# A change to a kernel

A Trainium2 kernel in raw Bass. Each change is traced through the code before it is run; then its result is given, and at the end why.

## The inputs

From the reference program:

~~~python
kernel_name = 'mk_dlrm_tower_d1_rec_r8_3a2b06'
~~~

The reference program's inputs, by name, type and shape:

~~~text
r_dense_features: float32 [512, 128]
ids: int32 [512, 26]
tbl_0: float32 [1000, 128]
tbl_1: float32 [12500, 128]
tbl_2: float32 [1250, 128]
tbl_3: float32 [1000, 128]
tbl_4: float32 [12500, 128]
tbl_5: float32 [1250, 128]
tbl_6: float32 [1000, 128]
tbl_7: float32 [125000, 128]
tbl_8: float32 [12500, 128]
tbl_9: float32 [1250, 128]
tbl_10: float32 [1250, 128]
tbl_11: float32 [1250, 128]
tbl_12: float32 [1250, 128]
tbl_13: float32 [12500, 128]
tbl_14: float32 [1250, 128]
tbl_15: float32 [1250, 128]
tbl_16: float32 [12500, 128]
tbl_17: float32 [12500, 128]
tbl_18: float32 [1000, 128]
tbl_19: float32 [1250, 128]
tbl_20: float32 [12500, 128]
tbl_21: float32 [1000, 128]
tbl_22: float32 [1250, 128]
tbl_23: float32 [12500, 128]
tbl_24: float32 [1000, 128]
tbl_25: float32 [1250, 128]
W_top1: float32 [607, 512]
b_top1: float32 [512]
W_top2: float32 [512, 256]
b_top2: float32 [256]
W_top3: float32 [256, 1]
~~~

## The kernel

This version passes the check below.

~~~python
import numpy as np
import concourse.bass as bass
from concourse import mybir
from contextlib import ExitStack
FP32 = mybir.dt.float32
FP32R = mybir.dt.float32r
BF16 = mybir.dt.bfloat16
INT32 = mybir.dt.int32
UINT32 = mybir.dt.uint32
ACT = mybir.ActivationFunctionType
ALU = mybir.AluOpType
P = 128
B = 512
D = 128
TABLE_ROWS = [1000, 12500, 1250, 1000, 12500, 1250, 1000, 125000, 12500, 1250, 1250, 1250, 1250,
              12500, 1250, 1250, 12500, 12500, 1000, 1250, 12500, 1000, 1250, 12500, 1000, 1250]
TABLES = len(TABLE_ROWS)
N = TABLES + 1
NPAD = 32
H1, H2 = 512, 256
F1, F2 = H1 // P, H2 // P
PAIRS = N * (N - 1) // 2
TILES = B // P
QUADS = P // NPAD
LOOKUP_FROM = [0, 0, 0, 0, 0, 0, 2, 2]
LOOKUPS = len(LOOKUP_FROM)
EARLY_LOOKUPS = LOOKUP_FROM.count(0)
BY_SIZE = sorted(range(TABLES), key=lambda f: TABLE_ROWS[f])
LOOKED_UP = BY_SIZE[:LOOKUPS]
GATHERED = sorted(BY_SIZE[LOOKUPS:])
SLOT_FEATURES = [f + 1 for f in LOOKED_UP] + [0] + [f + 1 for f in GATHERED]
DENSE_SLOT = LOOKUPS
FILL = 4
HALF = (N - 1) // 2
VECS = HALF + 1
VEC_SLOTS = -(-VECS // QUADS)
def gathered_slots(tile):
    return range(sum(first <= tile for first in LOOKUP_FROM), N)
def turn_fills(tile):
    slots = gathered_slots(tile)
    n = -(-len(slots) // FILL)
    return [range(max(slots.start, N - FILL * (n - k)), N - FILL * (n - k - 1)) for k in range(n)]
GATHERS = [(tile, slot) for tile in range(TILES) for slot in gathered_slots(tile) if slot != DENSE_SLOT]
GROUPS = P // QUADS
BANK = 512
GRAM_BANKS = 3
TURN_BANKS = 3
EARLY_TURNS = [2, 2, 2]
ROUND_GROUPS = [[16, 16], [16, 16], [16, 16], [16, 8, 8]]
FIRST_ROUND = [sum(len(rounds) for rounds in ROUND_GROUPS[:tile]) for tile in range(TILES + 1)]
def round_groups(tile, r):
    start = sum(ROUND_GROUPS[tile][:r])
    return range(start, start + ROUND_GROUPS[tile][r])
CHUNKS = [-(-TABLE_ROWS[f] // P) for f in LOOKED_UP]
CHUNKS_MAX = max(CHUNKS)
CHUNK_BASE = [sum(CHUNKS[:u]) for u in range(LOOKUPS + 1)]
TABLE_BUFS = 3
ONEHOT_MAX = max(n * (B - first * P) for n, first in zip(CHUNKS, LOOKUP_FROM))
WARM = [4, 4, 4, 4, 6, 2, 6]
WARM_UPS = 24
ACT_QUADS = 1
ACT_CHUNKS = 1
def dve_chunks(u):
    n = CHUNKS[u] - ACT_CHUNKS
    return [range(0, n // 2), range(n // 2, n)]
def chunk_rows(u, c):
    full = CHUNKS[u] - 1
    return P if c < full else TABLE_ROWS[LOOKED_UP[u]] - full * P
def chunk_row_ids():
    p = np.arange(P)
    columns = [p * (CHUNKS[u] - 1) + c if c < CHUNKS[u] - 1 else p + P * c
               for u in range(LOOKUPS) for c in range(CHUNKS[u])]
    return np.stack(columns, axis=1).astype(np.float32)
def pair_row(a, b):
    a, b = min(a, b), max(a, b)
    return D + a * N - a * (a + 1) // 2 + (b - a - 1)
def interaction_rows():
    rows = np.full((P, VEC_SLOTS), D + PAIRS + D)
    for t in range(VECS):
        for m in range(N):
            n = t if t < HALF and t < m <= t + HALF else t + HALF
            if m != n and m != t and (t < HALF or m < HALF):
                rows[(t % QUADS) * NPAD + m, t // QUADS] = pair_row(SLOT_FEATURES[n], SLOT_FEATURES[m])
    return rows
def schedule():
    steps = [("prepare", 0), ("prepare", 1)]
    def turns(tile, first, last):
        steps.extend(("turn", tile, k) for k in range(len(turn_fills(tile)))[first:last])
    for k in range(max(EARLY_LOOKUPS, len(turn_fills(0)))):
        if k < EARLY_LOOKUPS:
            steps.append(("lookup", k))
            if k + 2 < EARLY_LOOKUPS:
                steps.append(("prepare", k + 2))
        turns(0, k, k + 1)
    late = list(range(EARLY_LOOKUPS, LOOKUPS))
    steps += [("prepare", u) for u in late[:1]]
    def late_lookup():
        if late:
            u = late.pop(0)
            steps.append(("lookup", u))
            if late:
                steps.append(("prepare", u + 1))
    def grams(tile, first, last):
        steps.extend(("gram", tile, r) for r in range(len(ROUND_GROUPS[tile]))[first:last])
    def warm(count):
        steps.append(("warm", sum(kind == "gram" for kind, *_ in steps), count))
    warm(WARM[0])
    grams(0, 0, 1)
    turns(1, 0, 1)
    grams(0, 1, None)
    turns(1, 1, 2)
    warm(WARM[6])
    steps.append(("last_place", 0))
    late_lookup()
    turns(1, 2, None)
    for tile in range(1, TILES - 1):
        late_lookup()
        warm(WARM[1])
        grams(tile, 0, 1)
        turns(tile + 1, 0, 1)
        steps += [("layer1", tile - 1), ("relu1", tile - 1)]
        turns(tile + 1, 1, 2)
        grams(tile, 1, None)
        steps += [("last_place", tile), ("layer2", tile - 1)]
        turns(tile + 1, 2, 3)
        steps.append(("relu2", tile - 1))
        late_lookup()
        if tile == TILES - 2:
            warm(WARM[2])
            steps += [("layer1", tile), ("relu1", tile)]
        turns(tile + 1, 3, 4)
        steps += [("layer3", tile - 1), ("copy_y", tile - 1)]
        turns(tile + 1, 4, None)
    tile = TILES - 1
    warm(WARM[3])
    grams(tile, 0, 1)
    steps += [("layer2", tile - 1), ("relu2", tile - 1)]
    grams(tile, 1, 2)
    steps += [("layer3", tile - 1), ("copy_y", tile - 1)]
    grams(tile, 2, None)
    warm(WARM[4])
    steps += [("last_place", tile), ("layer1", tile), ("relu1", tile)]
    warm(WARM[5])
    steps += [("layer2", tile), ("relu2", tile), ("layer3", tile), ("copy_y", tile)]
    return steps
def dlrm_tower(nc, dense, ids, lookup_ids, row_ids, tables, w1_pairs, w1_dense, w2, w3, b1, b2,
               ident, low_mask, out):
    ctx = ExitStack()
    with ctx:
        def sb(name, shape, dt=FP32):
            return ctx.enter_context(nc.sbuf_tensor(name, shape, dt))
        def pb(name, shape):
            return ctx.enter_context(nc.psum_tensor(name, shape, FP32))
        def sem(name):
            return ctx.enter_context(nc.semaphore(name))
        ids_sb = sb("ids_sb", [P, TILES, TABLES], INT32)
        dense_sb = sb("dense_sb", [P, TILES, D])
        rows_sb = sb("rows_sb", [P, len(GATHERS), D])
        table_sb = sb("table_sb", [P, TABLE_BUFS, CHUNKS_MAX, D])
        lookup_ids_sb = sb("lookup_ids_sb", [P, TABLE_BUFS, B], INT32)
        high_sb = sb("high_sb", [P, 2, CHUNKS_MAX, D], FP32R)
        low_sb = sb("low_sb", [P, 2, CHUNKS_MAX, D], FP32R)
        row_ids_sb = sb("row_ids_sb", [P, CHUNK_BASE[LOOKUPS]])
        onehot_sb = sb("onehot_sb", [P, 2, ONEHOT_MAX], FP32R)
        zeros_sb = sb("zeros_sb", [P, BANK], BF16)
        ident_sb = sb("ident_sb", [P, P])
        mask_sb = sb("mask_sb", [P, HALF], INT32)
        w1p_sb = sb("w1p_sb", [P, VEC_SLOTS, H1])
        w1d_sb = sb("w1d_sb", [P, 2, H1])
        w2_sb = sb("w2_sb", [P, F1, H2])
        w3_sb = sb("w3_sb", [P, F2])
        b1_sb = sb("b1_sb", [P, F1])
        b2_sb = sb("b2_sb", [P, F2])
        feats = sb("feats", [P, B, NPAD])
        vecs = sb("vecs", [P, 2, VECS, GROUPS])
        pairs = sb("pairs", [P, VEC_SLOTS, 2, P])
        h1_sb = sb("h1_sb", [P, F1, P])
        h2_sb = sb("h2_sb", [P, F2, P])
        y_sb = table_sb[0:1, 0, 0:B // D, :].rearrange("p c d -> p (c d)")
        turn_ps = [pb(f"turn_ps{i}", [P, FILL, P]) for i in range(TURN_BANKS)]
        gram_ps = [pb(f"gram_ps{i}", [P, BANK]) for i in range(GRAM_BANKS)]
        h1_ps = pb("h1_ps", [P, F1, P])
        tail_ps = pb("tail_ps", [P, BANK])
        h2_ps = tail_ps[:, 0:H2].rearrange("p (f b) -> p f b", f=F2)
        y_ps = tail_ps[0:1, H2:H2 + P]
        ids_loaded = sem("ids_loaded")
        ident_loaded = sem("ident_loaded")
        dense_loaded = sem("dense_loaded")
        mask_loaded = sem("mask_loaded")
        row_ids_loaded = sem("row_ids_loaded")
        lookup_ids_loaded = [sem(f"lookup_ids_loaded{u}") for u in range(LOOKUPS)]
        table_loaded = [sem(f"table_loaded{u}") for u in range(LOOKUPS)]
        w1p_loaded = sem("w1p_loaded")
        w1d_loaded = sem("w1d_loaded")
        w2_loaded = sem("w2_loaded")
        small_loaded = sem("small_loaded")
        rows_gathered = [[sem(f"rows_gathered{t}_{k}") for k in range(len(turn_fills(t)))]
                         for t in range(TILES)]
        high_split = sem("high_split")
        low_split = sem("low_split")
        distance_made = sem("distance_made")
        onehot_dve = sem("onehot_dve")
        onehot_act = sem("onehot_act")
        chunk_used = sem("chunk_used")
        slots_zeroed = sem("slots_zeroed")
        zeros_made = sem("zeros_made")
        w1d_summed = sem("w1d_summed")
        turned = sem("turned")
        copied_act = sem("copied_act")
        copied_dve = sem("copied_dve")
        gram_done = sem("gram_done")
        high_taken = sem("high_taken")
        low_taken = sem("low_taken")
        placed_act = sem("placed_act")
        placed_dve = sem("placed_dve")
        h1_done = sem("h1_done")
        h1_relu = sem("h1_relu")
        h2_done = sem("h2_done")
        h2_relu = sem("h2_relu")
        y_done = sem("y_done")
        y_copied = sem("y_copied")
        y_stored = sem("y_stored")
        def onehots(u, chunks):
            rows = B - LOOKUP_FROM[u] * P
            at = onehot_sb[:, u % 2, chunks[0] * rows:(chunks[-1] + 1) * rows]
            return at.rearrange("p (c b) -> p c b", b=rows)
        steps = schedule()
        fills = [step for step in steps if step[0] in ("lookup", "turn")]
        def copier(step):
            if step[0] == "lookup" or step[1] == 0:
                return "act"
            return "act" if step[2] % 2 else "dve"
        copied = {"act": copied_act, "dve": copied_dve}
        def copies(i, engine):
            return sum(copier(step) == engine for step in fills[:i])
        def wait_copied(engine, i):
            for name, copied_by in copied.items():
                if copies(i, name):
                    engine.wait_ge(copied_by, copies(i, name))
        def run(own):
            for kind, *args in steps:
                if kind in own:
                    own[kind](*args)
        def wait_filled(engine, i):
            if fills[i][0] == "lookup":
                engine.wait_ge(chunk_used, CHUNK_BASE[fills[i][1] + 1])
            else:
                engine.wait_ge(turned, sum(kind == "turn" for kind, *_ in fills[:i + 1]))
        block = ctx.enter_context(nc.Block())
        @block.sync
        def _(sp):
            def load_lookup(u):
                at, table, full = u % TABLE_BUFS, tables[LOOKED_UP[u]], CHUNKS[u] - 1
                if u >= TABLE_BUFS:
                    sp.wait_ge(onehot_act, ACT_CHUNKS * (u - TABLE_BUFS + 1))
                    sp.wait_ge(onehot_dve, 2 * (u - TABLE_BUFS + 1))
                    sp.wait_ge(low_split, u - TABLE_BUFS + 1)
                sp.dma_start(lookup_ids_sb[:, at, :], lookup_ids[u:u + 1, :].to_broadcast([P, B])).then_inc(
                    lookup_ids_loaded[u], 16)
                sp.dma_start(table_sb[:, at, 0:full, :], table[0:full * P, :].rearrange(
                    "(p c) d -> p c d", c=full)).then_inc(table_loaded[u], 16)
                sp.dma_start(table_sb[0:chunk_rows(u, full), at, full, :],
                             table[full * P:, :]).then_inc(table_loaded[u], 16)
            sp.dma_start(ids_sb[:, :, :], ids).then_inc(ids_loaded, 16)
            sp.dma_start(row_ids_sb[:, :], row_ids).then_inc(row_ids_loaded, 16)
            load_lookup(0)
            sp.dma_start(ident_sb[:, :], ident).then_inc(ident_loaded, 16)
            sp.dma_start(dense_sb[:, :, :], dense).then_inc(dense_loaded, 16)
            for u in range(1, TABLE_BUFS):
                load_lookup(u)
            sp.dma_start(mask_sb[:, :], low_mask).then_inc(mask_loaded, 16)
            sp.dma_start(w1d_sb[:, :, :], w1_dense).then_inc(w1d_loaded, 16)
            sp.dma_start(b1_sb[:, :], b1).then_inc(small_loaded, 16)
            sp.dma_start(b2_sb[:, :], b2).then_inc(small_loaded, 16)
            sp.dma_start(w3_sb[:, :], w3).then_inc(small_loaded, 16)
            for u in range(TABLE_BUFS, LOOKUPS):
                load_lookup(u)
            sp.dma_start(w1p_sb[:, :, :], w1_pairs).then_inc(w1p_loaded, 16)
            sp.dma_start(w2_sb[:, :, :], w2).then_inc(w2_loaded, 16)
            sp.wait_ge(y_copied, TILES)
            sp.dma_start(out, y_sb[:, :]).then_inc(y_stored, 16)
            sp.wait_ge(y_stored, 16)
        @block.gpsimd
        def _(pool):
            pool.wait_ge(ids_loaded, 16)
            for tile in range(TILES):
                for k, slots in enumerate(turn_fills(tile)):
                    for slot in slots:
                        if slot != DENSE_SLOT:
                            f = SLOT_FEATURES[slot] - 1
                            pool.indirect_dma_start(
                                out=rows_sb[:, GATHERS.index((tile, slot)), :], out_offset=None, in_=tables[f],
                                in_offset=bass.IndirectOffsetOnAxis(
                                    ids_sb[:, tile, f:f + 1].bitcast(UINT32), 0),
                            ).then_inc(rows_gathered[tile][k], 16)
        @block.tensor
        def _(pe):
            def next_bank(step):
                i = fills.index(step)
                if i >= TURN_BANKS:
                    engine = copier(fills[i - TURN_BANKS])
                    pe.wait_ge(copied[engine], copies(i - TURN_BANKS + 1, engine))
                return turn_ps[i % TURN_BANKS]
            def turn(tile, k):
                bank, slots = next_bank(("turn", tile, k)), turn_fills(tile)[k]
                if tile == 0 and k == 0:
                    pe.wait_ge(ident_loaded, 16)
                    pe.wait_ge(dense_loaded, 16)
                if gathers := sum(slot != DENSE_SLOT for slot in slots):
                    pe.wait_ge(rows_gathered[tile][k], 16 * gathers)
                for n, slot in enumerate(slots):
                    rows = dense_sb[:, tile, :] if slot == DENSE_SLOT else rows_sb[:, GATHERS.index((tile, slot)), :]
                    last = nc.tensor.transpose(bank[:, n, :], rows, ident_sb[:, :])
                last.then_inc(turned, 1)
            def lookup(u):
                cols = slice(LOOKUP_FROM[u] * P, B)
                bank = next_bank(("lookup", u))[:, :, :].rearrange("p n b -> p (n b)")[:, cols]
                pe.wait_ge(high_split, u + 1)
                pe.wait_ge(low_split, u + 1)
                for c in range(CHUNKS[u]):
                    for part, chunks in enumerate(dve_chunks(u)):
                        if c == chunks[0]:
                            pe.wait_ge(onehot_dve, 2 * u + part + 1)
                    if c >= CHUNKS[u] - ACT_CHUNKS:
                        pe.wait_ge(onehot_act, ACT_CHUNKS * (u + 1) - (CHUNKS[u] - 1 - c))
                    rows = chunk_rows(u, c)
                    picked = onehots(u, [c])[0:rows, 0, :]
                    nc.tensor.matmul(bank, high_sb[0:rows, u % 2, c, :], picked, start=c == 0, stop=False)
                    nc.tensor.matmul(bank, low_sb[0:rows, u % 2, c, :], picked,
                                     start=False, stop=c == CHUNKS[u] - 1).then_inc(chunk_used, 1)
            def gram_round(tile, r):
                i = FIRST_ROUND[tile] + r
                if i == 0:
                    pe.wait_ge(slots_zeroed, 1)
                if r == 0:
                    wait_copied(pe, 1 + fills.index(("turn", tile, len(turn_fills(tile)) - 1)))
                if i >= GRAM_BANKS:
                    pe.wait_ge(low_taken, i - GRAM_BANKS + 1)
                for n, g in enumerate(round_groups(tile, r)):
                    for q in range(QUADS):
                        b = tile * P + q * GROUPS + g
                        last = nc.tensor.matmul(
                            gram_ps[i % GRAM_BANKS][q * NPAD:(q + 1) * NPAD, n * N:(n + 1) * N],
                            feats[:, b, :], feats[:, b, 0:N], start=True, stop=True)
                last.then_inc(gram_done, 1)
            def layer1(tile):
                cols = slice(tile * P, (tile + 1) * P)
                if tile == 0:
                    pe.wait_ge(w1p_loaded, 16)
                    pe.wait_ge(w1d_summed, 1)
                else:
                    pe.wait_ge(h1_relu, F1 * tile)
                pe.wait_ge(placed_dve, FIRST_ROUND[tile + 1])
                pe.wait_ge(placed_act, FIRST_ROUND[tile + 1])
                for f in range(F1):
                    fs = slice(f * P, (f + 1) * P)
                    nc.tensor.matmul(h1_ps[:, f, :], w1d_sb[:, 0, fs], feats[:, cols, DENSE_SLOT],
                                     start=True, stop=False)
                    for s in range(VEC_SLOTS):
                        k = min(QUADS, VECS - s * QUADS) * NPAD
                        last = nc.tensor.matmul(h1_ps[:, f, :], w1p_sb[0:k, s, fs], pairs[0:k, s, tile % 2, :],
                                                start=False, stop=s == VEC_SLOTS - 1)
                last.then_inc(h1_done, 1)
            def layer2(tile):
                if tile == 0:
                    pe.wait_ge(w2_loaded, 16)
                else:
                    pe.wait_ge(h2_relu, tile)
                    pe.wait_ge(y_copied, tile)
                for c in range(F2):
                    for f in range(F1):
                        if c == 0:
                            pe.wait_ge(h1_relu, F1 * tile + f + 1)
                        last = nc.tensor.matmul(h2_ps[:, c, :], w2_sb[:, f, c * P:(c + 1) * P], h1_sb[:, f, :],
                                                start=f == 0, stop=f == F1 - 1)
                last.then_inc(h2_done, 1)
            def layer3(tile):
                pe.wait_ge(h2_relu, tile + 1)
                if tile == 0:
                    pe.wait_ge(small_loaded, 48)
                for c in range(F2):
                    last = nc.tensor.matmul(y_ps, w3_sb[:, c:c + 1], h2_sb[:, c, :],
                                            start=c == 0, stop=c == F2 - 1)
                last.then_inc(y_done, 1)
            def warm(rounds, count):
                if rounds >= GRAM_BANKS and count:
                    pe.wait_ge(low_taken, rounds - GRAM_BANKS + 1)
                for _ in range(count):
                    nc.tensor.matmul(gram_ps[rounds % GRAM_BANKS][:, :], zeros_sb[:, 0:P], zeros_sb[:, :],
                                     start=True, stop=True)
            pe.wait_ge(zeros_made, 1)
            for _ in range(WARM_UPS):
                nc.tensor.matmul(gram_ps[0][:, :], zeros_sb[:, 0:P], zeros_sb[:, :], start=True, stop=True)
            run({"lookup": lookup, "turn": turn, "gram": gram_round, "warm": warm,
                 "layer1": layer1, "layer2": layer2, "layer3": layer3})
        def copy_fill(copy, i):
            kind, which, *k = fills[i]
            if kind == "lookup":
                cols = slice(LOOKUP_FROM[which] * P, B)
                return copy(feats[:, cols, which], turn_ps[i % TURN_BANKS][:, :, :].rearrange("p n b -> p (n b)")[:, cols])
            slots = turn_fills(which)[k[0]]
            return copy(feats[:, which * P:(which + 1) * P, slots.start:slots.stop].rearrange("p b n -> p n b"),
                        turn_ps[i % TURN_BANKS][:, 0:len(slots), :])
        def gram_columns(tile, r, first, count):
            n = ROUND_GROUPS[tile][r]
            at = gram_ps[(FIRST_ROUND[tile] + r) % GRAM_BANKS][:, 0:n * N].rearrange("p (g c) -> p g c", c=N)
            return at[:, :, first:first + count]
        def vec_places(tile, r, last):
            groups = round_groups(tile, r)
            return vecs[:, tile % 2, 0:last, groups.start:groups.stop].rearrange("p t g -> p g t")
        def place(engine, copy, placed, tile, r, quads):
            engine.wait_ge(low_taken, FIRST_ROUND[tile] + r + 1)
            if r == 0 and tile >= 2:
                engine.wait_ge(h1_done, tile - 1)
            groups = round_groups(tile, r)
            for to in quads:
                slots = len(range(to, VECS, QUADS))
                for q in range(QUADS):
                    b = q * GROUPS
                    last = copy(pairs[to * NPAD:(to + 1) * NPAD, 0:slots, tile % 2, b + groups.start:b + groups.stop],
                                vecs[q * NPAD:(q + 1) * NPAD, tile % 2, to:VECS:QUADS, groups.start:groups.stop])
            last.then_inc(placed, 1)
        @block.scalar
        def _(act):
            def copy_out(*step):
                if copier(step) == "act":
                    i = fills.index(step)
                    wait_filled(act, i)
                    copy_fill(nc.scalar.copy, i).then_inc(copied_act, 1)
            def prepare(u):
                at, full, rest = u % TABLE_BUFS, CHUNKS[u] - 1, chunk_rows(u, CHUNKS[u] - 1)
                cols = slice(LOOKUP_FROM[u] * P, B)
                act.wait_ge(table_loaded[u], 32)
                if u >= 2:
                    act.wait_ge(chunk_used, CHUNK_BASE[u - 1])
                nc.scalar.copy(high_sb[:, u % 2, 0:full, :], table_sb[:, at, 0:full, :])
                nc.scalar.copy(high_sb[0:rest, u % 2, full, :], table_sb[0:rest, at, full, :]).then_inc(high_split, 1)
                if u == 0:
                    act.wait_ge(row_ids_loaded, 16)
                act.wait_ge(lookup_ids_loaded[u], 16)
                chunks = range(CHUNKS[u] - ACT_CHUNKS, CHUNKS[u])
                for c in chunks:
                    row = CHUNK_BASE[u] + c
                    nc.scalar.activation(onehots(u, [c])[:, 0, :], lookup_ids_sb[:, at, cols], ACT.Abs,
                                         bias=row_ids_sb[:, row:row + 1], scale=-1.0).then_inc(distance_made, 1)
                for s, c in enumerate(chunks):
                    act.wait_ge(distance_made, u * ACT_CHUNKS + s + 1)
                    picked = onehots(u, [c])[:, 0, :]
                    nc.scalar.activation(picked, picked.bitcast(FP32), ACT.Relu,
                                         bias=1.0, scale=-1.0).then_inc(onehot_act, 1)
            def take_high(tile, r):
                i = FIRST_ROUND[tile] + r
                act.wait_ge(gram_done, i + 1)
                if r == 0 and tile >= 2:
                    act.wait_ge(placed_dve, FIRST_ROUND[tile - 1])
                nc.scalar.copy(vec_places(tile, r, VECS), gram_columns(tile, r, HALF, VECS)).then_inc(high_taken, 1)
                if r > 0:
                    place_part(tile, r - 1)
            def place_part(tile, r):
                place(act, nc.scalar.copy, placed_act, tile, r, range(QUADS - ACT_QUADS, QUADS))
            def copy_y(tile):
                act.wait_ge(y_done, tile + 1)
                if tile == 0:
                    act.wait_ge(low_split, LOOKUPS)
                nc.scalar.copy(y_sb[:, tile * P:(tile + 1) * P], y_ps).then_inc(y_copied, 1)
            run({"prepare": prepare, "lookup": lambda u: copy_out("lookup", u),
                 "turn": lambda tile, k: copy_out("turn", tile, k), "gram": take_high,
                 "last_place": lambda tile: place_part(tile, len(ROUND_GROUPS[tile]) - 1), "copy_y": copy_y})
        @block.vector
        def _(dve):
            def copy_out(*step):
                if copier(step) == "dve":
                    i = fills.index(step)
                    wait_filled(dve, i)
                    copy_fill(nc.vector.tensor_copy, i).then_inc(copied_dve, 1)
            def prepare(u):
                at, full, rest = u % TABLE_BUFS, CHUNKS[u] - 1, chunk_rows(u, CHUNKS[u] - 1)
                cols = slice(LOOKUP_FROM[u] * P, B)
                if u >= 2:
                    dve.wait_ge(chunk_used, CHUNK_BASE[u - 1])
                dve.wait_ge(lookup_ids_loaded[u], 16)
                for part, chunks in enumerate(dve_chunks(u)):
                    for c in chunks:
                        row = CHUNK_BASE[u] + c
                        last = nc.vector.tensor_scalar(onehots(u, [c])[:, 0, :], lookup_ids_sb[:, at, cols],
                                                       row_ids_sb[:, row:row + 1], None, ALU.is_equal)
                    last.then_inc(onehot_dve, 1)
                    if part == 0:
                        dve.wait_ge(high_split, u + 1)
                        nc.vector.tensor_tensor(low_sb[:, u % 2, 0:full, :], table_sb[:, at, 0:full, :],
                                                high_sb[:, u % 2, 0:full, :].bitcast(FP32), ALU.subtract)
                        nc.vector.tensor_tensor(low_sb[0:rest, u % 2, full, :], table_sb[0:rest, at, full, :],
                                                high_sb[0:rest, u % 2, full, :].bitcast(FP32),
                                                ALU.subtract).then_inc(low_split, 1)
            def take_low(tile, r):
                i = FIRST_ROUND[tile] + r
                if i == 0:
                    dve.wait_ge(w1d_loaded, 16)
                    nc.vector.tensor_tensor(w1d_sb[:, 0, :], w1d_sb[:, 0, :], w1d_sb[:, 1, :],
                                            ALU.add).then_inc(w1d_summed, 1)
                    dve.wait_ge(mask_loaded, 16)
                dve.wait_ge(high_taken, i + 1)
                where = mask_sb[:, :].unsqueeze(1).to_broadcast([P, ROUND_GROUPS[tile][r], HALF])
                nc.vector.copy_predicated(vec_places(tile, r, HALF), where,
                                          gram_columns(tile, r, 0, HALF)).then_inc(low_taken, 1)
                place(dve, nc.vector.tensor_copy, placed_dve, tile, r, range(QUADS - ACT_QUADS))
            def relu1(tile):
                dve.wait_ge(h1_done, tile + 1)
                if tile == 0:
                    dve.wait_ge(small_loaded, 48)
                else:
                    dve.wait_ge(h2_done, tile)
                for f in range(F1):
                    nc.vector.tensor_scalar(h1_sb[:, f, :], h1_ps[:, f, :], b1_sb[:, f:f + 1], 0.0,
                                            ALU.add, ALU.max).then_inc(h1_relu, 1)
            def relu2(tile):
                dve.wait_ge(h2_done, tile + 1)
                if tile > 0:
                    dve.wait_ge(y_done, tile)
                for c in range(F2):
                    last = nc.vector.tensor_scalar(h2_sb[:, c, :], h2_ps[:, c, :], b2_sb[:, c:c + 1], 0.0,
                                                   ALU.add, ALU.max)
                last.then_inc(h2_relu, 1)
            nc.vector.memset(zeros_sb[:, :], 0.0).then_inc(zeros_made, 1)
            nc.vector.memset(feats[:, :, N:NPAD], 0.0).then_inc(slots_zeroed, 1)
            dve.wait_ge(row_ids_loaded, 16)
            run({"prepare": prepare, "lookup": lambda u: copy_out("lookup", u),
                 "turn": lambda tile, k: copy_out("turn", tile, k), "gram": take_low,
                 "relu1": relu1, "relu2": relu2})
def kernel(**inputs):
    import concourse.bacc as bacc
    from concourse.bass_utils import run_bass_kernel_spmd
    host = {name: np.asarray(a) for name, a in inputs.items()}
    w1 = host["W_top1"]
    w1_padded = np.concatenate([w1, np.zeros((1, H1), w1.dtype)])
    m = np.arange(P)[:, None] % NPAD
    t = np.arange(HALF)[None, :]
    split = lambda a, parts: np.ascontiguousarray(a.reshape(parts, P, -1).transpose(1, 0, 2))
    arrays = {
        "dense": split(host["r_dense_features"], TILES),
        "ids": split(host["ids"], TILES),
        "lookup_ids": np.ascontiguousarray(host["ids"][:, LOOKED_UP].T),
        "row_ids": chunk_row_ids(),
        "w1_pairs": w1_padded[interaction_rows()],
        "w1_dense": np.ascontiguousarray(np.stack([w1[:D], w1[D + PAIRS:]], axis=1)),
        "w2": split(host["W_top2"], F1),
        "w3": np.ascontiguousarray(host["W_top3"].reshape(F2, P).T),
        "b1": np.ascontiguousarray(host["b_top1"].reshape(F1, P).T),
        "b2": np.ascontiguousarray(host["b_top2"].reshape(F2, P).T),
        "ident": np.eye(P, dtype=np.float32),
        "low_mask": ((m > t) & (m <= t + HALF)).astype(np.int32),
    }
    for f in range(TABLES):
        arrays[f"tbl_{f}"] = np.ascontiguousarray(host[f"tbl_{f}"])
    nc = bacc.Bacc("TRN2", target_bir_lowering=False, num_devices=1)
    aps = {name: nc.dram_tensor(f"in_{name}", a.shape, mybir.dt.from_np(a.dtype), kind="ExternalInput").ap()
           for name, a in arrays.items()}
    out = nc.dram_tensor("y", (1, B), FP32, kind="ExternalOutput").ap()
    tables = [aps.pop(f"tbl_{f}") for f in range(TABLES)]
    dlrm_tower(nc, tables=tables, out=out, **aps)
    result = run_bass_kernel_spmd(nc, [{f"in_{name}": a for name, a in arrays.items()}], core_ids=[0])
    return result.results[0]["y"].reshape(B, 1)
~~~

## The check

Each version is built for the chip and then run in the instruction-level simulator with its race detector on. The run must end, and the outputs must be finite and agree with the reference within bounds. A version can fail by a data race, a semaphore race, a deadlock, NaN or inf, wrong values, a read of memory that it has not written, or a refusal by the build. The simulator fills memory that was never written with NaN and refuses most reads of bytes that still belong to an earlier tile.

## Change 1, to the kernel above

~~~diff
--- before.py
+++ after.py
@@ -22,7 +22,7 @@
 PAIRS = N * (N - 1) // 2
 TILES = B // P
 QUADS = P // NPAD
-LOOKUP_FROM = [0, 0, 0, 0, 0, 0, 2, 2]
+LOOKUP_FROM = [0, 0, 0, 0, 0, 0, 2, 2, 2]
 LOOKUPS = len(LOOKUP_FROM)
 EARLY_LOOKUPS = LOOKUP_FROM.count(0)
 BY_SIZE = sorted(range(TABLES), key=lambda f: TABLE_ROWS[f])
@@ -56,8 +56,8 @@
 CHUNK_BASE = [sum(CHUNKS[:u]) for u in range(LOOKUPS + 1)]
 TABLE_BUFS = 3
 ONEHOT_MAX = max(n * (B - first * P) for n, first in zip(CHUNKS, LOOKUP_FROM))
-WARM = [4, 4, 4, 4, 6, 2, 6]
-WARM_UPS = 24
+WARM = [3, 4, 4, 4, 6, 2, 0]
+WARM_UPS = 18
 ACT_QUADS = 1
 ACT_CHUNKS = 1
 def dve_chunks(u):
@@ -83,23 +83,21 @@
                 rows[(t % QUADS) * NPAD + m, t // QUADS] = pair_row(SLOT_FEATURES[n], SLOT_FEATURES[m])
     return rows
 def schedule():
-    steps = [("prepare", 0), ("prepare", 1)]
+    steps = []
+    def prepare(u):
+        if u < LOOKUPS and u not in prepared:
+            prepared.append(u)
+            steps.append(("prepare", u))
+    prepared = []
+    prepare(0)
+    prepare(1)
     def turns(tile, first, last):
         steps.extend(("turn", tile, k) for k in range(len(turn_fills(tile)))[first:last])
     for k in range(max(EARLY_LOOKUPS, len(turn_fills(0)))):
         if k < EARLY_LOOKUPS:
             steps.append(("lookup", k))
-            if k + 2 < EARLY_LOOKUPS:
-                steps.append(("prepare", k + 2))
+            prepare(k + 2)
         turns(0, k, k + 1)
-    late = list(range(EARLY_LOOKUPS, LOOKUPS))
-    steps += [("prepare", u) for u in late[:1]]
-    def late_lookup():
-        if late:
-            u = late.pop(0)
-            steps.append(("lookup", u))
-            if late:
-                steps.append(("prepare", u + 1))
     def grams(tile, first, last):
         steps.extend(("gram", tile, r) for r in range(len(ROUND_GROUPS[tile]))[first:last])
     def warm(count):
@@ -111,10 +109,12 @@
     turns(1, 1, 2)
     warm(WARM[6])
     steps.append(("last_place", 0))
-    late_lookup()
+    late = list(range(EARLY_LOOKUPS, LOOKUPS))
+    if late:
+        steps.append(("lookup", late.pop(0)))
     turns(1, 2, None)
+    prepare(EARLY_LOOKUPS + 1)
     for tile in range(1, TILES - 1):
-        late_lookup()
         warm(WARM[1])
         grams(tile, 0, 1)
         turns(tile + 1, 0, 1)
@@ -122,15 +122,19 @@
         turns(tile + 1, 1, 2)
         grams(tile, 1, None)
         steps += [("last_place", tile), ("layer2", tile - 1)]
+        if late:
+            steps.append(("lookup", late.pop(0)))
         turns(tile + 1, 2, 3)
         steps.append(("relu2", tile - 1))
-        late_lookup()
+        prepare(EARLY_LOOKUPS + 2)
         if tile == TILES - 2:
             warm(WARM[2])
             steps += [("layer1", tile), ("relu1", tile)]
         turns(tile + 1, 3, 4)
         steps += [("layer3", tile - 1), ("copy_y", tile - 1)]
         turns(tile + 1, 4, None)
+        if late:
+            steps.append(("lookup", late.pop(0)))
     tile = TILES - 1
     warm(WARM[3])
     grams(tile, 0, 1)
~~~

### Trace

1. The diff in order.
- `LOOKUP_FROM` gains a ninth entry, 2. This moves `LOOKUPS`, `LOOKED_UP`, `DENSE_SLOT`, `GATHERS`, `CHUNK_BASE`, the per-lookup semaphores, and the shapes of `rows_sb` and `row_ids_sb`.
- `WARM` and `WARM_UPS`: counts of dummy matmuls into `gram_ps`.
- `schedule()` start: a `prepare(u)` helper with a `prepared` list. The early loop calls `prepare(k + 2)` without the early limit, and the old `late_lookup` goes.
- Before the tile loop: lookup 6, the turns of tile 1, then `prepare(EARLY_LOOKUPS + 1)`.
- In the tile loop: the lookup at the top goes. One is placed after `layer2`, `prepare(EARLY_LOOKUPS + 2)` follows `relu2`, and a further lookup ends the body. Touched are `turn_ps`, `feats`, `high_sb`, `low_sb`, `onehot_sb`, and the waits built from the order of `fills`.

2. Derived numbers. The six 1000-row tables are 0, 3, 6, 18, 22, 24; the next three by stable sort are 2, 5, 9 with 1250 rows. `CHUNKS` is 8 six times and 10 three times. `CHUNK_BASE` is 0, 8, 16, 24, 32, 40, 48, 58, 68, 78. `DENSE_SLOT` is 9. `gathered_slots` is 6..26 for tiles 0 and 1, and 9..26 for tiles 2 and 3. So slots 6, 7, 8 of tiles 2 and 3 come only from lookups 6, 7, 8.

3. Fills. Tile 0 has 21 slots and six fills; the first is `range(6, 7)` and the dense slot 9 falls in `range(7, 11)`. The ident and dense waits sit at `tile == 0 and k == 0`, earlier on the same queue. Tile 2 has 18 slots and five fills, the first `range(9, 11)`: one dense slot, one gather, wait 16. The Pool loop issues exactly one gather there. Counts agree.

4. Space. `GATHERS` falls from 76 to 20 + 20 + 17 + 17 = 74, which saves 1024 bytes per partition. `row_ids_sb` grows by 40 bytes. `ONEHOT_MAX` stays at 8 * 512 = 4096. Two semaphores are added to about seventy. No space problem.

5. The new order, run by hand.
- prepare 0, 1; then lookup 0, prepare 2, turn(0,0); and so on to lookup 4, prepare 6, turn(0,4); lookup 5, prepare 7, turn(0,5).
- warm 3, gram(0,0), turn(1,0), gram(0,1), turn(1,1), last_place 0, lookup 6, turns(1,2..5). `prepare(7)` is a no-op.
- tile 1: warm 4, gram(1,0), turn(2,0), layer1 0, relu1 0, turn(2,1), gram(1,1), last_place 1, layer2 0, lookup 7, turn(2,2), relu2 0, prepare 8, turn(2,3), layer3 0, copy_y 0, turn(2,4), lookup 8.
- tile 2: warm 4, gram(2,0), turn(3,0), and so on; `late` is now empty.

Each of the nine lookups and prepares appears once, each prepare before its lookup.

6. Does the earlier prepare overwrite operands of a running lookup? Prepare 7 writes half 1 of `high_sb`, `low_sb` and `onehot_sb`. ScalarE and VectorE both execute `wait_ge(chunk_used, CHUNK_BASE[u - 1])` = 48, which is the end of lookup 5. Prepare 6 waits for 40, the end of lookup 4. Prepare 8 waits for 58, the end of lookup 6. Those waits close it.

7. Can the loads hang? `load_lookup(7)` waits for `onehot_act` 5, `onehot_dve` 10, `low_split` 5, all raised by prepares 0 to 4. `load_lookup(8)` needs 6, 12, 6, from prepares 0 to 5. Both precede their consumers. `copy_y(0)` waits for `low_split` at 9, which VectorE raises in prepare 8. That step stands before `copy_y(0)` in the list and needs only lookup 6, `high_split` 9 and the loads. ScalarE's part of prepare 8 also stands earlier on its queue. No cycle.

8. Are lookup 7 and layer2 0 entangled? PE runs layer2(0) after relu1(0), which VectorE meets first. Lookup 7's bank is freed by the fill three earlier, turn(1,5), whose copy is earlier on ScalarE. relu2(0) waits for `h2_done` 1, already issued before lookup 7. No hang here.

9. Does gram(2,0) wait for lookup 8? It reads `feats[:, b, :]` and `feats[:, b, 0:N]` for b from 256, so slot 8 is included. The producer is the ScalarE copy `copy(feats[:, cols, which], ...)` with `which` = 8 and cols 256..511. The wait is `wait_copied(pe, 1 + fills.index(("turn", tile, len(turn_fills(tile)) - 1)))`, that is, all fills up to and including turn(2,4). Lookup 8 follows turn(2,4) in `fills`, so it is outside.

ScalarE count up to there: lookups 0 to 7 give 8, tile 0 turns 6, tile 1 odd turns 3, tile 2 odd turns 2; total 19. Lookup 8's copy is the twentieth. VectorE's count is 3 + 3 = 6. PE therefore waits for `copied_act` >= 19, and the copy that writes slot 8 makes it 20.

10. Could another wait order it? Before gram(2,0), warm waits `low_taken` >= 4 - 3 + 1 = 2 and the gram itself waits the same value; these come from rounds 0 and 1, long before. Lookup 8's own `next_bank` waits for turn(2,2), an older fill. PE order places the lookup 8 matmuls before the gram, but the copy is on ScalarE and waits for `chunk_used` 78; the Trainium skill (architecture overview) states that engines run in parallel and synchronize only through semaphores. ScalarE's queue order puts the copy before `take_high(2,0)`, which only orders it against the gram's consumer. Nothing orders the write of slot 8 against the matmul read.

11. Do the other lookups have the same gap? Lookups 6 and 7 precede turn(2,4) in `fills`, so counts 14 or more and 19 cover them. gram(3,0) waits through turn(3,4), which covers lookup 8. Only the tile 2 gram rounds are exposed. gram(2,1) follows turn(3,0) and turn(3,1), whose bank waits reach back to turn(2,3) and turn(2,4), not lookup 8.

12. Which symptom? Four 512-column warm matmuls stand between lookup 8 and gram(2,0). The copy of 256 columns out of PSUM on ScalarE may land in that time, so the values could come out right. If the read came first, slot 8 of tile 2 would be unwritten bytes, NaN. Either way the pair PE read against ScalarE write on `feats` is unordered on every schedule, which the race detector catches.

13. Remaining places. `WARM[6]` = 0 gives an empty loop. `WARM_UPS` 18 is only timing. `interaction_rows` follows `SLOT_FEATURES`, which is rebuilt consistently. `y_sb` lies over table buffer 0, used by lookups 0, 3, 6; the wait for `low_split` 9 covers them all.

14. Forecast. The certain fault is the missing order between lookup 8's copy into `feats` slot 8 and gram(2,0). NaN is only a possible consequence depending on timing, so a data race ranks first.

Verdict before the run: it fails with a data race (chance of passing: 4 in 100).

### Result

The version failed with a data race.

~~~text
RaceCondition: Single-core race (core 0)
WRITE(feats) without proper synchronization with prior op READ(feats) which is PE instruction #532, but this WRITE is only synchronized with PE instructions through #527.
Prior Instruction I-977 :  PE Matmult wait:S[low_taken]>=2 out=[dt.float32@gram_ps1_set:[[512, 32], [1, 27]]] in=[dt.float32@feats_set+8192:[[16384, 128], [1, 27]], dt.float32@feats_set+8192:[[16384, 128], [1, 32]]] start_tensor_calc=True stop_tensor_calc=True tile_size=(128, 32) tile_position=(0, 0) 
Current Instruction I-1550 : ACT TensorCopy wait:S[chunk_used]>=78 out=[dt.float32@feats_set+8200:[[16384, 128], [32, 256]]] in=[dt.float32@turn_ps1_set+256:[[512, 128], [1, 256]]]  update:S[copied_act]++1
~~~

## Trying a fix

Step 9 found it: the READ at `feats_set+8192` is the first matmul of gram(2,0), the WRITE at `+8200` lookup 8's copy, the twentieth on `copied_act`. The `wait_copied` bound must count every fill scheduled before the gram; this keeps the new schedule.

~~~diff
--- before.py
+++ after.py
@@ -338,5 +338,6 @@
                     pe.wait_ge(slots_zeroed, 1)
                 if r == 0:
-                    wait_copied(pe, 1 + fills.index(("turn", tile, len(turn_fills(tile)) - 1)))
+                    before = steps[:steps.index(("gram", tile, 0))]
+                    wait_copied(pe, sum(kind in ("lookup", "turn") for kind, *_ in before))
                 if i >= GRAM_BANKS:
                     pe.wait_ge(low_taken, i - GRAM_BANKS + 1)
~~~

Before gram(2,0), 26 fills now give waits of 20 on `copied_act` and 6 on `copied_dve`, so the slot 8 copy is ordered first. The other tiles keep their bounds, 12, 19 and 31 fills. The copy needs only `chunk_used` 78, issued earlier on PE, so no cycle appears. The remaining risk is a second fault in the earlier prepares that the race hid; their waits look complete. Chance of passing: 93 in 100.

The patched version passed the check.

The passing run confirms the order and shows no second fault; the patched version was not run on a chip. The patch cures the fault: at this `LOOKUP_FROM` only gram(2,0)'s bound changes, from 25 fills to 26. The patch gives up the unsafe overlap, PE reading before that copy ends. Listing lookup 8 before turn(2,4) would also bring it under the old bound, but that was not run.

## Why change 1 failed

A wait built from a position in `fills` covers the steps listed up to that position and nothing after it, so a gram's bound must include every fill whose writes it reads, unless another wait orders that fill's copy before the gram. The rule comes from the code's counts and the Trainium skill's architecture overview, under which engines synchronize only through semaphores. In the original kernel both late lookups precede turn(2,4) in `fills`. A chip is exposed to the same fault: PE can read slot 8 before it is written.

The trace in hindsight. The forecast was right. Steps 9 and 10 decided it: the first found the bound one increment short, the second excluded the other waits. Step 2 has one false number: "0, 3, 6, 18, 22, 24" should read 0, 3, 6, 18, 21, 24, since table 22 has 1250 rows; nothing later uses it. The result settles the doubt of step 12: the gram read came before the copy in the simulated run, despite the four warm matmuls.

To carry over. When a schedule change moves a producer in a list from which wait counts are computed, check that every consumer's count still reaches that producer's increment, or that another wait orders the two; a wait keyed to the last turn covers only lookups listed before it.
